# A change to a kernel

A Trainium2 kernel in raw Bass. Each change is traced through the code before it is run; then its result is given, and at the end why.

## The inputs

The reference program's inputs, by name, type and shape:

~~~text
L0_attn_a_x: float32 [4, 1024, 128]
L0_attn_a_wq: float32 [128, 128]
L0_attn_a_aq: float32 [16, 128]
L0_attn_a_bq: float32 [128, 16]
L0_attn_a_wk: float32 [128, 128]
L0_attn_a_ak: float32 [16, 128]
L0_attn_a_bk: float32 [128, 16]
L0_attn_a_wv: float32 [128, 128]
L0_attn_a_av: float32 [16, 128]
L0_attn_a_bv: float32 [128, 16]
L0_attn_a_wo: float32 [128, 128]
L0_attn_a_ao: float32 [16, 128]
L0_attn_a_bo: float32 [128, 16]
L0_attn_b_Wq: float32 [128, 128]
L0_attn_b_bq: float32 [128]
L0_attn_b_Wkd: float32 [128, 64]
L0_attn_b_bkd: float32 [64]
L0_attn_b_Wku: float32 [32, 256]
L0_attn_b_bku: float32 [256]
L0_attn_b_Wo: float32 [128, 128]
L0_attn_b_bo: float32 [128]
L0_ffn_router_w: float32 [8, 128]
L0_ffn_w1: float32 [8, 512, 128]
L0_ffn_w2: float32 [8, 128, 512]
~~~

## The kernel

This version passes the check below. Parts that the changes do not touch are left out, as marked.

~~~python
from contextlib import ExitStack
import concourse.bass as bass
from concourse import mybir
ALU = mybir.AluOpType
ACT = mybir.ActivationFunctionType
AX = mybir.AxisListType
F32 = mybir.dt.float32
BF16 = mybir.dt.bfloat16
U32 = mybir.dt.uint32
I32 = mybir.dt.int32
P = 128
D = 128
B = 4
S = 1024
NT = B * S
TILES = NT // P
H = 16
HD = D // H
EPS = 1e-5
NEG = -1e30
HG = 4
ROWG = 2
SLOTS = HG // ROWG
GROUPS = B * (H // HG)
QB = S // P
CH = 512
PARTS = 3
VW = 32
LARGE = [(0, 2), (1, 1), (2, 0), (0, 1), (1, 0), (0, 0)]
SMALL = [(1, 2), (2, 1), (2, 2)]
LROWS = len(LARGE) * HD
SROWS = len(SMALL) * HD
MROW = SROWS
AROWS = LROWS
E_N = 8
FF = 512
FC = FF // P
PAIRS = 2 * TILES
STEP = 8
UNROLL = 8
XTILES = -(-((PAIRS * P + E_N * (P - 1)) // P) // UNROLL) * UNROLL
UNITS = [(0, 0), (0, 3), (0, 2), (0, 1),
         (1, 0), (1, 1), (1, 2), (1, 3), (1, 7), (1, 6), (1, 5), (1, 4)]
NU = len(UNITS)
NDIAG = sum(j >= 4 * c for c, j in UNITS)
LAST = {c: max(u for u, (cc, _) in enumerate(UNITS) if cc == c) for c in (0, 1)}
LOW_KEYS_LAST = UNITS.index((1, 3))
PBUF = 4
LAG = 2
def unit_cols(u):
    c, j = UNITS[u]
    q0 = max(P * j, CH * c)
    return q0, CH * (c + 1) - q0
WAYS = 6
BY_DIAGONAL, BY_PAST = 3, 4
POSITIONS = (0, 2, 1, 3)
def max_steps():
    steps = []
    for half in range(2):
# ... lines 60 to 63 left out
        steps += [("diagonal", half, None, s) for s in range(SLOTS)]
    return steps
STEPS = max_steps()
BANKS = ROWG * len(STEPS)
LOW_STEPS = sum(half == 0 for _, half, _, _ in STEPS)
# ... lines 69 to 122 stand in the diff
class Norm:
    def __init__(self, nc, ctx, tag, x, xn, xnT, ident):
        sb = lambda n, s: ctx.enter_context(nc.sbuf_tensor(f"{tag}_{n}", s, F32))
        sem = lambda n: ctx.enter_context(nc.semaphore(f"{tag}_{n}"))
        self.nc, self.x, self.xn, self.xnT, self.ident = nc, x, xn, xnT, ident
        self.stats = sb("stats", [P, TILES, 6])
        self.mv = sb("mv", [P, TILES, 2])
        self.rstd = sb("rstd", [P, TILES])
        self.v, self.w = sb("v", [P, 4]), sb("w", [P, 4])
        self.bits = ctx.enter_context(nc.sbuf_tensor(f"{tag}_bits", [P, 4], I32))
        self.bank = [ctx.enter_context(nc.psum_tensor(f"{tag}_xT{i}", [P, CH], F32)) for i in range(2)]
        self.steps, self.xn_ready, self.xn_pool = sem("norm_steps"), sem("xn_ready"), sem("xn_pool")
        self.turned, self.copied = sem("turned"), sem("copied")
        self.sems = [self.steps, self.xn_ready, self.xn_pool, self.turned, self.copied]
    def normalise(self, dve, c, between=lambda i: None):
# ... lines 138 to 153 left out
        for i in range(NEWTON):
# ... lines 155 to 157 left out
            nc.vector.tensor_tensor(w, y, y, ALU.mult).then_inc(self.steps, 1)
            between(3 * i + 3)
            dve.wait_ge(self.steps, done + 1)
            nc.vector.scalar_tensor_tensor(out=w, in0=w, scalar=-0.5, in1=v, op0=ALU.mult,
                                           op1=ALU.mult).then_inc(self.steps, 1)
# ... lines 163 to 169 left out
    def scale(self, engine, c, tiles, done):
        for t in (4 * c + i for i in tiles):
            engine.tensor_scalar(self.xn[:, t, :], self.x[:, t, :], self.mv[:, t, 0:1], self.rstd[:, t:t + 1],
                                 ALU.subtract, ALU.mult).then_inc(done, 1)
# ... lines 174 to 179 left out
    def turn(self, pe, c):
        nc = self.nc
        self.wait_xn(pe, c + 1)
        if c >= 2:
            pe.wait_ge(self.copied, c - 1)
        for i in range(4):
            last = nc.tensor.transpose(self.bank[c % 2][:, i * P:(i + 1) * P], self.xn[:, 4 * c + i, :], self.ident[:])
        last.then_inc(self.turned, 1)
    def copy(self, act, c):
        act.wait_ge(self.turned, c + 1)
        self.nc.scalar.activation(self.xnT[:, c * CH:(c + 1) * CH], self.bank[c % 2][:], ACT.Copy).then_inc(self.copied, 1)
class Adder:
    def __init__(self, nc, ctx, tag, x, gate, y_dram, buffers):
        self.buffers = buffers
        sem = lambda n: ctx.enter_context(nc.semaphore(f"{tag}_{n}"))
        self.nc, self.x, self.gate, self.y_dram = nc, x, gate, y_dram
        self.y = [ctx.enter_context(nc.sbuf_tensor(f"{tag}_y{i}", [P, 2, 4, D], F32)) for i in range(self.buffers)]
        self.loaded = [sem(f"y_loaded{i}") for i in range(self.buffers)]
        self.scaled, self.first_added, self.added = sem("scaled"), sem("first_added"), sem("added")
        self.sems = [*self.loaded, self.scaled, self.first_added, self.added]
# ... lines 200 to 206 left out
    def scale(self, act, c):
        act.wait_ge(self.loaded[c % self.buffers], 32 * (c // self.buffers + 1))
        y = self.y[c % self.buffers]
        for i in range(4):
            self.nc.scalar.activation(y[:, 0, i, :], y[:, 0, i, :], ACT.Copy,
                                      scale=self.gate[:, 0, 4 * c + i:4 * c + i + 1]).then_inc(self.scaled, 1)
# ... lines 213 to 225 left out
    for row, parts in enumerate(products):
# ... lines 227 to 244 left out
def project(nc, tag, x, xn, xnT, ident, x_in, results, v_sb, k, loaded, wq, wk,
            wv, bq, bk, bv, latent, spent):
    N = NT // CH
    with ExitStack() as ctx:
        sb = lambda n, s, d: ctx.enter_context(nc.sbuf_tensor(f"{tag}_{n}", s, d))
        sem = lambda n: ctx.enter_context(nc.semaphore(f"{tag}_{n}"))
        ps = lambda n: [ctx.enter_context(nc.psum_tensor(f"{tag}_{n}{i}", [P, CH], F32)) for i in range(2)]
        qk_bank, v_bank, l_bank = ps("qk"), ps("v"), ps("l")
        parts = [sb(f"parts{i}", [P, PARTS, CH], BF16) for i in range(4)]
        rest = [sb(f"rest{i}", [P, CH], F32) for i in range(2)]
        gl = [sb(f"gl{i}", [64, CH], F32) for i in range(2)] if latent else None
        norm = Norm(nc, ctx, tag, x, xn, xnT, ident)
# ... lines 257 to 259 left out
        stored = [[sem(f"stored{s}_{i}") for i in range(2)] for s in range(2)]
# ... lines 261 to 387 left out
        def _(sp):
            for c in range(adder.buffers if adder else 0):
                adder.load(sp, c)
            for c in range(N):
                if c == 4:
                    for s in range(2):
                        for i in range(2):
                            sp.wait_ge(stored[s][i], 16 * STORES[s])
# ... lines 396 to 399 left out
                seq, half = divmod(c, S // CH)
                cols = slice(half * CH, (half + 1) * CH)
                for s, names in enumerate((("qL", "qS"), ("kL", "kS"))):
                    sp.wait_ge(third_done, 2 * c + s + 1)
                    for name, runs in zip(names, PLACES[s]):
                        for row, slot, n in runs:
                            sp.dma_start(k[name + "_dram"][seq, :, row:row + n, cols],
                                         parts[(2 * c + s) % 4][:, slot:slot + n, :]).then_inc(stored[s][c % 2], 16)
# ... lines 408 to 414 stand in the diff
    with ExitStack() as ctx:
        sb = lambda n, s, d: ctx.enter_context(nc.sbuf_tensor(f"{tag}_{n}", s, d))
        ps = lambda n, s: ctx.enter_context(nc.psum_tensor(f"{tag}_{n}", s, F32))
        sem = lambda n: ctx.enter_context(nc.semaphore(f"{tag}_{n}"))
        qL, qS, kL, kS, v = k["qL"], k["qS"], k["kL"], k["kS"], k["v"]
        prob = [sb(f"prob{i}", [P, HG, CH], F32) for i in range(PBUF)]
        ways = [sb(f"ways{i}", [P, ROWG, SLOTS, 4, WAYS], F32) for i in range(2)]
        mx = [sb(f"mx{i}", [P, ROWG, SLOTS * 4], F32) for i in range(2)]
        cut = [sb(f"cut{i}", [P, ROWG, PARTS, SLOTS * 4], BF16) for i in range(2)]
# ... lines 424 to 432 stand in the diff
        lo_loaded, hi_loaded = loaded
        v_set = sem("v_set")
        ring_ready, ring_free = sem("ring_ready"), sem("ring_free")
# ... lines 436 to 442 stand in the diff
            with eng.Fori(0, GROUPS // 2 - 1) as i:
                body(2 * i + 1, i, 1, False, False)
                body(2 * i + 2, i + 1, 0, False, False)
            body(GROUPS - 1, GROUPS // 2 - 1, 1, False, True)
        @block.sync
        def _(sp):
            def send(par, half):
                n = PARTS * SLOTS * 4
                for r in range(ROWG):
                    dst = qS[par][64 * r + MROW:64 * r + MROW + PARTS, half, :, :]
                    sp.dma_start(dst.rearrange("a s (i q) -> a (s i) q", q=P),
                                 mrow[half][n * r:n * (r + 1), :]).then_inc(m_loaded, 16)
            def load(g, par, half):
                load_group(nc, sp, k, loaded, g, par, half)
            load(1, 1, 0)
            load(1, 1, 1)
            sp.wait_ge(st_free, 1)
# ... lines 460 to 487 stand in the diff
        @block.gpsimd
        def _(pool):
# ... lines 490 to 496 stand in the diff
            def cut_max(n, half):
                parts = cut[half]
                pool.wait_ge(joined, n + 1)
                nc.gpsimd.tensor_tensor(parts[:, :, 0, :], mx[half][:], zero[:], ALU.add).then_inc(chain, 1)
                pool.wait_ge(chain, 3 * n + 1)
                nc.gpsimd.tensor_tensor(rest[:], mx[half][:], parts[:, :, 0, :], ALU.subtract).then_inc(chain, 1)
                pool.wait_ge(chain, 3 * n + 2)
                nc.gpsimd.tensor_tensor(parts[:, :, 1, :], rest[:], zero[:], ALU.add).then_inc(chain, 1)
                pool.wait_ge(chain, 3 * n + 3)
                nc.gpsimd.tensor_tensor(parts[:, :, 2, :], rest[:], parts[:, :, 1, :], ALU.subtract).then_inc(cut_done, 1)
            fill = pool.alloc_register(f"{tag}_fill")
            pool.reg_mov(fill, 0)
            nc.gpsimd.memset(zero[:], 0.0)
            values(0, 0)
# ... lines 511 to 517 stand in the diff
                            pool.wait_ge(pv_done, NU * g)
                        values(g + 1, 1 - par)
                    for what, x, y in ORDER[u]:
# ... lines 521 to 527 stand in the diff
                                                pattern=[[0, HG], [1, P]], channel_multiplier=-1
                                                ).then_inc(sel_done, 1)
# ... lines 530 to 552 stand in the diff
                        act.wait_ge(pv_done, NU * g + u - PBUF + 1)
                    for what, x, y in ORDER[u]:
                        if skipped((what, x, y), first, last):
                            continue
                        bank = (odd + at) % 2
                        if what == "scores":
                            act.wait_ge(st_ready, base + at + 1)
                            nc.scalar.activation(prob[u % PBUF][:, ROWG * x:ROWG * (x + 1), 0:n], st[bank][:, :, 0:n],
# ... lines 561 to 574 stand in the diff
            def maxima(par, step, at, bank):
                what, half, i, s = STEPS[step]
                q, kk, first = qL[par], kL[par], half * CH
                rows = [slice(64 * r, 64 * r + LROWS) for r in range(ROWG)]
                all64 = [slice(64 * r, 64 * r + 64) for r in range(ROWG)]
# ... lines 580 to 624 left out
            def st_wait(at):
                if not (isinstance(at, int) and at < 2):
                    pe.wait_ge(st_free, at - 1)
            def turn_max(n, half, at, bank):
                st_wait(at)
# ... lines 630 to 641 stand in the diff
                keys, queries = slice(j * P, (j + 1) * P), slice(q0 - c * CH, q0 - c * CH + n)
                st_wait(at)
                for r in range(ROWG):
                    rows = slice(64 * r, 64 * r + LROWS)
                    nc.tensor.matmul(st[bank][:, r, 0:n], kL[par][rows, s, keys], qL[par][rows, c, s, queries],
                                     start=True, stop=False, skip_group_check=True)
                for r in range(ROWG):
                    rows = slice(64 * r, 64 * r + AROWS)
                    last = nc.tensor.matmul(st[bank][:, r, 0:n], kS[par][rows, s, keys], qS[par][rows, c, s, queries],
                                            start=False, stop=True, skip_group_check=True)
                last.then_inc(st_ready, 1)
            def product(g, par, w, back, first, last):
                c, j = UNITS[w]
                q0, n = unit_cols(w)
                off = q0 - c * CH
                if w == 0:
                    pe.wait_ge(v_set, g + 1)
                if w in (0, LAST[0] + 1) and not (first and w == 0):
                    pe.wait_ge(o_copied, 2 * g + (w > 0))
# ... lines 661 to 670 stand in the diff
                                            skip_group_check=True)
                made.then_inc(pv_done, 1)
            pe.wait_ge(lo_loaded[0], NL)
            pe.wait_ge(hi_loaded[0], NL)
            for step in range(len(STEPS)):
                maxima(0, step, ROWG * step, ROWG * step % RING)
# ... lines 677 to 683 stand in the diff
                        if not last:
                            pe.wait_ge(lo_loaded[1 - par], NL * (nth + par + 1))
                    if u == LAST[0] + 1:
                        pe.wait_ge(m_loaded, NM * (2 * g + 2))
                    for what, x, y in ORDER[u]:
                        if skipped((what, x, y), first, last):
                            continue
                        bank = (odd + at) % 2
                        if what == "scores":
                            scores(par, u, x, base + at, bank)
                        elif what == "maxima":
                            if x == LOW_STEPS:
                                pe.wait_ge(hi_loaded[1 - par], NL * (nth + par + 1))
                            maxima(1 - par, x, BANKS * (g + 1) + ROWG * x, ROWG * x % RING)
                        elif what == "product":
                            back = u < LAG
                            if not (first and back):
# ... lines 701 to 713 stand in the diff
            def row_max(n, at, bank):
                what, half, i, s = STEPS[n // ROWG]
                r = n % ROWG
                dve.wait_ge(ring_ready, at + 1)
                to = ways[half]
                if what == "past":
                    dst, src = to[:, r, s, POSITIONS.index(i), BY_PAST:BY_PAST + 1], ring[bank][:]
                elif what == "across":
                    dst, src = to[:, r, :, POSITIONS.index(2), 0], ring[bank][:].rearrange("p (s k) -> p s k", s=SLOTS)
                else:
                    src = ring[bank][:].rearrange("p (t k) -> p t k", t=4)
                    if what == "diagonal":
                        dst = to[:, r, s, :, BY_DIAGONAL]
                    else:
                        last = POSITIONS.index(1) * WAYS + WAYS - 1
                        dst = to[:, r, s, :, :].rearrange("p i w -> p (i w)")[:, last:last + 4]
                nc.vector.tensor_reduce(dst, src, AX.X, ALU.max).then_inc(ring_free, 1)
            def join_max(half, seen):
                dve.wait_ge(ring_free, seen)
# ... lines 733 to 747 stand in the diff
            for n in range(BANKS):
                row_max(n, n, n % RING)
                if n == LOW_BANKS - 1:
# ... lines 751 to 814 stand in the diff
                    for i in range(4):
                        t = 4 * m + i
                        last = nc.tensor.matmul(logit_bank[m % 2][:, i, :], xnT[:, t * P:(t + 1) * P], router,
                                                start=True, stop=True)
# ... lines 819 to 839 stand in the diff
                if bo is not None and n < N:
                    for t in range(4 * n, 4 * n + 4):
# ... lines 842 to 847 stand in the diff
                if i == 0:
                    dve.wait_ge(logits_made, c + 1)
                    nc.vector.tensor_copy(logits[:, 4 * c:4 * c + 4, :], logit_bank[c % 2][:]).then_inc(logits_got, 1)
                elif i < 5:
                    t = 4 * c + i - 1
                    dve.wait_ge(logits_got, c + 1)
                    nc.vector.max(top[:, t, :], logits[:, t, :]).then_inc(tops, 1)
                elif i < 9:
                    t = 4 * c + i - 5
                    dve.wait_ge(tops, t + 1)
                    nc.vector.max_index(at[:, t, :], top[:, t, :], logits[:, t, :]).then_inc(at_done, 1)
            for n in range(N + LAGGING):
                if n < N:
                    dve.wait_ge(made, n + 1)
                    if bo is not None:
                        dve.wait_ge(biased, 4 * n + 4)
                    xs = x[:, 4 * n:4 * n + 4, :]
                    nc.vector.tensor_tensor(xs, o_bank[n % 2][:].rearrange("p (i d) -> p i d", d=D), xs,
                                            ALU.add).then_inc(added, 1)
                    dve.wait_ge(added, n + 1)
                    norm.normalise(dve, n, (lambda i: top_of(n - LAGGING, i)) if n >= LAGGING else (lambda i: None))
# ... lines 869 to 876 stand in the diff
                             xn[:, c * QB:(c + 1) * QB, :]).then_inc(xn_out, 16)
            sp.wait_ge(xn_out, 16 * B)
def route(nc, tag, top, at, k, gate, take, give, tile_expert):
    with ExitStack() as ctx:
        sb = lambda n, s, d=F32: ctx.enter_context(nc.sbuf_tensor(f"{tag}_{n}", s, d))
        ps = lambda n, s: ctx.enter_context(nc.psum_tensor(f"{tag}_{n}", s, F32))
        sem = lambda n: ctx.enter_context(nc.semaphore(f"{tag}_{n}"))
        before = ps("before", [P, E_N, PAIRS])
        total = ps("total", [P, E_N, PAIRS])
        inverse_parts = ps("inverse", [P, 2, XTILES])
# ... lines 887 to 894 left out
        ntile, end, shift = sb("ntile", [P, E_N]), sb("end", [P, E_N]), sb("shift", [P, E_N])
# ... lines 896 to 905 left out
        inverse = sb("inverse_sum", [P, XTILES])
        spare, pair0, wrap = sb("spare", [P, XTILES]), sb("pair0", [P, XTILES]), sb("wrap", [P, XTILES])
        exp_done, small = sem("exp_done"), sem("small")
        hot_done, counted = sem("hot_done"), sem("counted")
        placed = sem("placed")
        rows_hot, tiles_hot, mixed = sem("rows_hot"), sem("tiles_hot"), sem("mixed")
        token_id = sem("token_id")
        tile_id = [sem("tile_id_pool"), sem("tile_id_dve")]
# ... lines 914 to 1034 left out
    N = XTILES // UNROLL
    G0, P0 = 2 * N * turn_no, N * turn_no
    with ExitStack() as ctx:
        sb = lambda n, s, d=F32: ctx.enter_context(nc.sbuf_tensor(f"{tag}_{n}", s, d))
        sem = lambda n: ctx.enter_context(nc.semaphore(f"{tag}_{n}"))
        ps = lambda n: [ctx.enter_context(nc.psum_tensor(f"{tag}_{n}{i}", [P, CH], F32)) for i in range(2)]
        t_bank, h_bank, y_bank = ps("t"), ps("h"), ps("y")
# ... lines 1042 to 1048 left out
        indexed, turned, xT_ready, w_ready = sem("indexed"), sem("turned"), sem("xT_ready"), sem("w_ready")
# ... lines 1050 to 1098 left out
            def turn(j, r):
                t = UNROLL * j + r
                if not (isinstance(j, int) and t < 2):
                    pe.wait_ge(xT_ready, t - 1)
                pe.wait_ge(gathered[r % XB], 16 * (2 * j + r // XB + 1 + G0))
                nc.tensor.transpose(t_bank[r % 2][:, 0:P], xg[r % XB][:], ident[:]).then_inc(turned, 1)
# ... lines 1105 to 1178 left out
    N = TILES // 4
# ... lines 1180 to 1205 left out
def hybrid_block(nc, a, out):
    with ExitStack() as ctx:
        sb = lambda n, s, d=F32: ctx.enter_context(nc.sbuf_tensor(n, s, d))
        x = sb("x", [P, TILES, D])
        xn = sb("xn", [P, TILES, D])
        xnT = sb("xnT", [P, NT])
        ident = sb("ident", [P, P])
# ... lines 1213 to 1224 left out
        top, at = sb("top", [P, TILES, 8]), sb("at", [P, TILES, 8], U32)
# ... lines 1226 to 1230 left out
        router = sb("router", [P, E_N])
        wA = {n: sb(f"wA_{n}", [P, D]) for n in "qkvo"}
        lora_a = {n: sb(f"lora_a_{n}", [16, D]) for n in "qkvo"}
        lora_b = {n: sb(f"lora_b_{n}", [16, D]) for n in "qkvo"}
        b_wq, b_wo = sb("b_wq", [P, D]), sb("b_wo", [P, D])
        b_wkd, b_wku = sb("b_wkd", [P, 64]), sb("b_wku", [64, 2 * D])
        b_bq, b_bk, b_bkd = sb("b_bq", [P, 1]), sb("b_bk", [P, 1]), sb("b_bkd", [64, 1])
# ... lines 1238 to 1244 stand in the diff
        xn_dram = nc.dram_tensor("xn_rows", (NT, D), F32).ap()
        y_dram = nc.dram_tensor("expert_rows", (2 * NT + XTILES * P, D), F32).ap()
        x_in = [ctx.enter_context(nc.semaphore(f"x_in{c}")) for c in range(B)]
        loaded = [[[ctx.enter_context(nc.semaphore(f"loaded_{layer}{half}{par}")) for par in range(2)]
                   for half in range(2)] for layer in "ab"]
        later_in = ctx.enter_context(nc.semaphore("later_in"))
        bias = a["bku"]
        later = [(router[:], a["router"]), (b_wq[:], a["b_wq"]), (b_wo[:], a["b_wo"]),
                 (b_wkd[:], a["b_wkd"]), (b_wku[0:32, :], a["b_wku"]), (b_wku[32:64, :], a["b_wku"]),
                 (b_bq[:], a["bq"].unsqueeze(1)), (b_bk[:], bias[0:D].unsqueeze(1)),
                 (b_bkd[:], a["bkd"].unsqueeze(1)), (b_bv[:], bias[D:2 * D].partition_broadcast(P)),
                 (b_bo[:], a["bo"].partition_broadcast(P)), (w1[:], a["w1"]), (w2[:], a["w2"])]
        gathered = [ctx.enter_context(nc.semaphore(f"gathered{i}")) for i in range(4)]
        put = [ctx.enter_context(nc.semaphore(f"put{i}")) for i in range(UNROLL)]
        consts = {"ident": ident, "ident_bf": ident_bf, "mask": mask, "pick": pick, "earlier": earlier, "all_ones": all_ones,
# ... lines 1260 to 1265 stand in the diff
            w_in, c0, folded, lora_done = sem("w_in"), sem("c0"), sem("folded"), sem("lora_done")
            c1, padded = sem("c1"), sem("padded")
            spent = [w_in, c0, c1, padded, folded, lora_done]
            bank = c2.enter_context(nc.psum_tensor("fold", [P, 4, D], F32))
            block = c2.enter_context(nc.Block())
# ... lines 1271 to 1276 left out
            def _(act):
                for m in "qkvo":
                    for dst, src in ((wA[m], a["wT_" + m]), (lora_a[m], a["la_" + m]), (lora_b[m], a["lb_" + m])):
                        act.dma_start(dst[:], src).then_inc(w_in, 16)
            @block.gpsimd
            def _(pool):
# ... lines 1283 to 1303 left out
                nc.gpsimd.affine_select(out=pick[:, 0, 0:64], in_=pick[:, 0, 0:64], compare_op=ALU.not_equal, fill=1.0,
                                        base=0, pattern=[[-1, 64]], channel_multiplier=1).then_inc(c0, 1)
                pool.wait_ge(c0, 5)
                nc.gpsimd.affine_select(out=pick[:, 0, 0:64], in_=pick[:, 0, 0:64], compare_op=ALU.not_equal, fill=1.0,
                                        base=-64, pattern=[[-1, 64]], channel_multiplier=1).then_inc(c0, 1)
# ... lines 1309 to 1312 left out
                nc.gpsimd.tensor_copy(ident_bf[:], ident[:]).then_inc(c0, 1)
                nc.gpsimd.tensor_copy(count_up_bf[:], count_up[:]).then_inc(c0, 1)
                nc.gpsimd.tensor_copy(count_steps[:], count_up[:].unsqueeze(2).broadcast_to([P, P, STEP])).then_inc(c0, 1)
                for i in range(2):
                    nc.gpsimd.memset(v[i][:, :, :, HD:HD + 1], 1.0).then_inc(padded, 1)
                    nc.gpsimd.memset(v[i][:, :, :, HD + 1:VW], 0.0).then_inc(padded, 1)
# ... lines 1319 to 1325 left out
            def _(dve):
                for i in range(2):
                    nc.vector.memset(qS[i][:], 0.0).then_inc(padded, 1)
                    nc.vector.memset(kS[i][:], -1.0).then_inc(padded, 1)
                dve.wait_ge(lora_done, 1)
                for n, m in enumerate("qkvo"):
                    nc.vector.scalar_tensor_tensor(out=wA[m][:], in0=bank[:, n, :], scalar=1.0 / 16, in1=wA[m][:],
                                                   op0=ALU.mult, op1=ALU.add).then_inc(folded, 1)
# ... lines 1334 to 1348 stand in the diff
def kernel(**inputs):
    import numpy as np
    import concourse.bacc as bacc
    from concourse.bass_utils import run_bass_kernel_spmd
    def get(n):
# ... lines 1354 to 1361 left out
    arrays.update(
        w1=w1.transpose(2, 0, 1),
        w2=w2.reshape(w2.shape[0], w2.shape[1], 4, 128).transpose(3, 0, 2, 1),
        router=get("L0_ffn_router_w").T,
# ... lines 1366 to 1378 left out
~~~

## The check

Each version is built for the chip and then run in the instruction-level simulator with its race detector on. The run must end, and the outputs must be finite and agree with the reference within bounds. A version can fail by a data race, a semaphore race, a deadlock, NaN or inf, wrong values, a read of memory that it has not written, or a refusal by the build. The simulator fills memory that was never written with NaN and refuses most reads of bytes that still belong to an earlier tile.

## Change 1, to the kernel above

~~~diff
--- before.py
+++ after.py
@@ -69,54 +69,57 @@
 LOW_BANKS = ROWG * LOW_STEPS
 RING = 3
 assert BANKS % RING == 0
+BODY = (
+    "scores maxima scores product maxima",
+    "scores turn1 maxima product copy scores maxima",
+    "scores product maxima scores",
+    "scores maxima scores product",
+    "scores maxima scores product maxima",
+    "scores scores maxima product copy turn0 maxima",
+    "scores maxima scores product maxima",
+    "scores scores maxima product",
+    "scores maxima product scores",
+    "scores maxima product scores maxima",
+    "scores product scores maxima",
+    "scores scores maxima product",
+)
 def plan():
-    made = []
-    for u in range(NU):
-        w = (u - LAG) % NU
-        n, m = unit_cols(u)[1], unit_cols(w)[1]
-        first, product, second = ("scores", 0, 0), ("product", w, 0), ("scores", 1, 0)
-        items = [first, second, product]
-        for item in items:
-            made.append((u, item, n if item[0] == "scores" else 2 * m + 160))
-    total = sum(cost for *_, cost in made)
-    order, step, at = [[] for _ in range(NU)], 0, 0
-    for u, item, cost in made:
-        order[u].append(item)
-        if (u, item) == (1, ("scores", 0, 0)):
-            order[u].append(("turn", 1, 0))
-        at += cost
-        while step < len(STEPS) and at >= (step + 0.5) * 0.96 * total / len(STEPS) - cost / 2:
-            order[u].append(("maxima", step, 0))
-            step += 1
-            if at < (step + 0.5) * 0.96 * total / len(STEPS):
-                break
-    assert step == len(STEPS)
+    order, step = [], 0
+    for u, body in enumerate(BODY):
+        items, pair, w = [], 0, (u - LAG) % NU
+        for what in body.split():
+            if what == "scores":
+                items.append((what, pair, 0))
+                pair += 1
+            elif what == "maxima":
+                items.append((what, step, 0))
+                step += 1
+            elif what == "product":
+                items.append((what, w, 0))
+            elif what == "copy":
+                items.append((what, UNITS[w][0], int(u < LAG)))
+            else:
+                items.append(("turn", 1, 0) if what == "turn1" else ("turn", 0, 1))
+        order.append(items)
     order[0].append(("parts", 1, 0))
-    order[5].append(("parts", 0, 1))
-    order[6].append(("turn", 0, 1))
-    for c, back in ((1, 1), (0, 0)):
-        u = (LAST[c] + LAG) % NU
-        order[u].insert(1 + order[u].index(("product", LAST[c], 0)), ("copy", c, back))
-        order[u + 1].append(("out", c, back))
-        order[u + 2].append(("norm", c, back))
+    order[4].append(("parts", 0, 1))
     return order
 ORDER = plan()
-USES = ("scores", "turn", "out")
+assert sum(what == "maxima" for items in ORDER for what, *_ in items) == len(STEPS)
+USES = ("scores", "turn")
 def skipped(item, first, last):
     what, x, y = item
-    return (first and what in ("copy", "out", "norm") and y == 1) or (
+    return (first and what == "copy" and y == 1) or (
         last and (what == "maxima" or (what in ("parts", "turn") and y == 1)))
-def uses(first, last):
+def uses(last):
     return [(what, x if what != "scores" else (u, x)) for u, items in enumerate(ORDER) for what, x, y in items
-            if what in USES and not skipped((what, x, y), first, last)]
-PER_GROUP = len(uses(False, False))
-assert PER_GROUP % 2 == 0 and len(uses(True, False)) == PER_GROUP - 1
-def use_base(g, first):
-    return 1 if first else PER_GROUP * g
-def use_at(what, x, first, last):
-    return uses(first, last).index((what, x))
-def use_bank(what, x, first, last):
-    return (use_base(0, first) + use_at(what, x, first, last)) % 2
+            if what in USES and not skipped((what, x, y), False, last)]
+PER_GROUP = len(uses(False))
+assert PER_GROUP % 2 == 0
+def use_base(g):
+    return 1 + PER_GROUP * g
+def use_at(what, x, last):
+    return uses(last).index((what, x))
 NEWTON = 3
 POOL_TILES = 1
 NORM_STEPS = 11 + 3 * NEWTON
@@ -408,7 +411,42 @@
             for s in range(2):
                 for i in range(2):
                     sp.wait_ge(stored[s][i], 16 * STORES[s] * (N // 2))
-def attention(nc, tag, v_sb, ctx_sb, k, loaded, later, later_in, spent):
+class Results:
+    def __init__(self, nc, ctx, tag, k):
+        sem = lambda n: ctx.enter_context(nc.semaphore(f"{tag}_{n}"))
+        self.nc, self.o_dram, self.r_dram = nc, k["o_dram"], k["r_dram"]
+        self.cT, self.spread, self.sums, self.inverse = k["cT"], k["spread"], k["sums"], k["inverse"]
+        self.o_copied, self.stored, self.inverted = sem("o_copied"), sem("o_stored"), sem("inverted")
+        self.sums_in, self.inverse_out = sem("sums_in"), sem("inverse_out")
+        self.rows_in = sem("rows_in")
+        self.scaled = sem("o_scaled")
+    def store(self, sp, oT, g, c):
+        sp.wait_ge(self.o_copied, 2 * g + c + 1)
+        dst = bass.AP(self.o_dram.tensor, g * (P * S) + c * CH, [[S, P], [1, CH]])
+        sp.dma_start(dst, oT[:]).then_inc(self.stored, 16)
+    def fetch_sums(self, sp, b):
+        sp.wait_ge(self.stored, 16 * 2 * (H // HG) * (b + 1))
+        src = bass.AP(self.o_dram.tensor, (b * H * VW + HD) * S, [[VW * S, H], [P, S // P], [1, P]])
+        sp.dma_start(self.sums[:, b, :], src).then_inc(self.sums_in, 16)
+    def invert(self, dve, first, end):
+        dve.wait_ge(self.sums_in, 16 * end)
+        self.nc.vector.reciprocal(self.inverse[:, first:end, :], self.sums[:, first:end, :]).then_inc(self.inverted, end - first)
+    def put_inverse(self, sp, b):
+        sp.wait_ge(self.inverted, b + 1)
+        sp.dma_start(bass.AP(self.r_dram.tensor, b * H * S, [[P, P], [1, P]]), self.inverse[:, b, :]
+                     ).then_inc(self.inverse_out, 16)
+    def fetch_rows(self, sp, b):
+        sp.dma_start(self.cT[:, b * S:(b + 1) * S], bass.AP(self.o_dram.tensor, b * H * VW * S, [[VW * S, H], [S, HD], [1, S]])
+                     ).then_inc(self.rows_in, 16)
+    def fetch_inverse(self, sp, b, put):
+        sp.wait_ge(self.inverse_out, 16 * put)
+        sp.dma_start(self.spread[:, b * S:(b + 1) * S], bass.AP(self.r_dram.tensor, b * H * S, [[S, H], [0, HD], [1, S]])
+                     ).then_inc(self.rows_in, 16)
+    def scale(self, eng, engine, n):
+        eng.wait_ge(self.rows_in, 32 * (B - 1 if n < 2 * (B - 1) else B))
+        cols = slice(n * CH, (n + 1) * CH)
+        engine.tensor_tensor(self.cT[:, cols], self.cT[:, cols], self.spread[:, cols], ALU.mult).then_inc(self.scaled, 1)
+def attention(nc, tag, v_sb, results, k, loaded, later, later_in, spent):
     SCALE = float(HD) ** -0.5
     MPARTS = ROWG * PARTS * SLOTS * 4
     NM = ROWG * 16
@@ -424,9 +462,7 @@
         zero = sb("zero", [P, ROWG, SLOTS * 4], F32)
         rest = sb("rest", [P, ROWG, SLOTS * 4], F32)
         mrow = [sb(f"mrow{i}", [MPARTS, P], BF16) for i in range(2)]
-        oT = sb("oT", [P, CH], F32)
-        turned_o = [sb(f"turned_o{i}", [P, 4, HG, VW], F32) for i in range(2)]
-        rec = [sb(f"rec{i}", [P, 4, HG], F32) for i in range(2)]
+        oT = [sb(f"oT{i}", [P, CH], F32) for i in range(2)]
         st = [ps(f"st{i}", [P, ROWG, CH]) for i in range(2)]
         ring = [ps(f"ring{i}", [P, CH]) for i in range(RING)]
         pv = ps("pv", [P, CH])
@@ -436,7 +472,7 @@
         joined, chain, cut_done = sem("joined"), sem("chain"), sem("cut_done")
         ways_set, m_loaded = sem("ways_set"), sem("m_loaded")
         st_ready, st_free, sel_done, pv_done = sem("st_ready"), sem("st_free"), sem("sel_done"), sem("pv_done")
-        o_copied, rec_done, normed = sem("o_copied"), sem("rec_done"), sem("normed")
+        o_copied = results.o_copied
         block = ctx.enter_context(nc.Block())
         def groups(eng, body):
             body(0, 0, 0, True, False)
@@ -460,28 +496,38 @@
             send(0, 0)
             for dst, src in later:
                 sp.dma_start(dst, src).then_inc(later_in, 16)
-            def step(g, par, first, last):
-                base = use_base(g, first)
-                sp.wait_ge(st_free, base + use_at("turn", 1, first, last) + 1)
+            def step(g, par, first, last, half_done=lambda: None):
+                sp.wait_ge(st_free, use_base(g) + use_at("turn", 1, last) + 1)
                 send(par, 1)
-                if last:
-                    return
-                sp.wait_ge(st_free, base + use_at("turn", 0, first, last) + 1)
-                send(1 - par, 0)
+                if not first:
+                    results.store(sp, oT[1], g - 1, 1)
+                half_done()
+                results.store(sp, oT[0], g, 0)
+                if not last:
+                    sp.wait_ge(st_free, use_base(g) + use_at("turn", 0, last) + 1)
+                    send(1 - par, 0)
             def step_and_load(g, par, first):
                 step(g, par, first, False)
-                base = use_base(g, first)
-                sp.wait_ge(st_ready, base + use_at("scores", (LOW_KEYS_LAST, SLOTS - 1), first, False) + 1)
+                sp.wait_ge(st_ready, use_base(g) + use_at("scores", (LOW_KEYS_LAST, SLOTS - 1), False) + 1)
                 load(g + 2, par, 0)
-                sp.wait_ge(st_ready, base + use_at("scores", (NU - 1, SLOTS - 1), first, False) + 1)
+                sp.wait_ge(st_ready, use_base(g) + use_at("scores", (NU - 1, SLOTS - 1), False) + 1)
                 load(g + 2, par, 1)
+            def sums():
+                for b in range(B - 1):
+                    results.fetch_sums(sp, b)
             step_and_load(0, 0, True)
             with sp.Fori(0, GROUPS // 2 - 2) as i:
                 step_and_load(2 * i + 1, 1, False)
                 step_and_load(2 * i + 2, 0, False)
             step_and_load(GROUPS - 3, 1, False)
             step(GROUPS - 2, 0, False, False)
-            step(GROUPS - 1, 1, False, True)
+            step(GROUPS - 1, 1, False, True, sums)
+            for b in range(B - 1):
+                results.put_inverse(sp, b)
+            for b in range(B - 1):
+                results.fetch_rows(sp, b)
+                results.fetch_inverse(sp, b, B - 1)
+            results.store(sp, oT[1], GROUPS - 1, 1)
             sp.wait_ge(m_loaded, 2 * GROUPS * NM)
             if later:
                 sp.wait_ge(later_in, 16 * len(later))
@@ -490,7 +536,7 @@
             for s in spent:
                 nc.gpsimd.sem_clear(s)
             spent[:] = [v_set, ring_ready, ring_free, joined, chain, cut_done, ways_set, m_loaded, st_ready, st_free,
-                        sel_done, pv_done, o_copied, rec_done, normed]
+                        sel_done, pv_done]
             def values(g, par):
                 nc.gpsimd.tensor_copy(v[par][:, :, :, 0:HD],
                                       v_sb[:, g, :, :].rearrange("p t (h d) -> p t h d", d=HD)).then_inc(v_set, 1)
@@ -511,7 +557,7 @@
             pool.wait_ge(v_set, 1)
             cut_max(0, 0)
             def body(g, nth, par, first, last):
-                base = use_base(g, first)
+                base = use_base(g)
                 for u, (c, j) in enumerate(UNITS):
                     if u == 6 and not last:
                         if not first:
@@ -521,7 +567,7 @@
                         if what == "parts" and not skipped((what, x, y), first, last):
                             cut_max(2 * (g + y) + x, x)
                     if j >= 4 * c:
-                        pool.wait_ge(st_free, base + use_at("scores", (u, SLOTS - 1), first, last) + 1)
+                        pool.wait_ge(st_free, base + use_at("scores", (u, SLOTS - 1), last) + 1)
                         pool.reg_mul(fill, fill, 2)
                         diag = prob[u % PBUF][:, :, 0:P]
                         nc.gpsimd.affine_select(out=diag, in_=diag, compare_op=ALU.is_ge, fill=fill, base=0,
@@ -530,23 +576,19 @@
             groups(pool, body)
         @block.scalar
         def _(act):
-            def copy_out(g, c):
+            def copy_out(g, c, first):
                 act.wait_ge(pv_done, NU * g + LAST[c] + 1)
-                nc.scalar.activation(oT[:], pv[:], ACT.Copy).then_inc(o_copied, 1)
+                if not first:
+                    act.wait_ge(results.stored, 16 * (2 * g + (1 if c else -1)))
+                nc.scalar.activation(oT[c][:], pv[:], ACT.Copy).then_inc(o_copied, 1)
             def copy_max(n, half, at, bank):
                 act.wait_ge(st_ready, at + 1)
                 if not (isinstance(n, int) and n < 2):
                     act.wait_ge(m_loaded, NM * (n - 1))
                 nc.scalar.activation(mrow[half][:], st[bank][0:MPARTS, 0, 0:P], ACT.Copy).then_inc(st_free, 1)
-            def copy_turned(g, c, at, bank, early):
-                act.wait_ge(st_ready, at + 1)
-                if not early:
-                    act.wait_ge(normed, 2 * g + c - 1)
-                nc.scalar.activation(turned_o[c][:].rearrange("p i h w -> p (i h w)"), st[bank][:, 0, :],
-                                     ACT.Copy).then_inc(st_free, 1)
             copy_max(0, 0, 0, 0)
             def body(g, nth, par, first, last):
-                base, at, odd = use_base(g, first), 0, use_base(0, first) % 2
+                base, at, odd = use_base(g), 0, use_base(0) % 2
                 for u in range(NU):
                     _, n = unit_cols(u)
                     if not (first and u < PBUF):
@@ -561,14 +603,11 @@
                                                  ACT.Exp, scale=SCALE).then_inc(st_free, 1)
                         elif what == "turn":
                             copy_max(2 * (g + y) + x, x, base + at, bank)
-                        elif what == "out":
-                            copy_turned(g - y, x, base + at, bank, first)
                         elif what == "copy":
-                            copy_out(g - y, x)
+                            copy_out(g - y, x, first and x == 0)
                         at += what in USES
                 if last:
-                    copy_out(g, 1)
-                    copy_turned(g, 1, base + at, (odd + at) % 2, False)
+                    copy_out(g, 1, False)
             groups(act, body)
         @block.tensor
         def _(pe):
@@ -630,12 +669,6 @@
                 pe.wait_ge(cut_done, n + 1)
                 nc.tensor.matmul(st[bank][0:MPARTS, 0, 0:P], cut[half][:].rearrange("p r a x -> p (r a x)"),
                                  k["ident_bf"][:], start=True, stop=True).then_inc(st_ready, 1)
-            def turn_out(g, c, at, bank):
-                st_wait(at)
-                pe.wait_ge(o_copied, 2 * g + c + 1)
-                for i in range(4):
-                    last = nc.tensor.transpose(st[bank][:, 0, i * P:(i + 1) * P], oT[:, i * P:(i + 1) * P], k["ident"][:])
-                last.then_inc(st_ready, 1)
             def scores(par, u, s, at, bank):
                 c, j = UNITS[u]
                 q0, n = unit_cols(u)
@@ -661,10 +694,8 @@
                 if j >= 4 * c:
                     d = sum(jj >= 4 * cc for cc, jj in UNITS[:w + 1])
                     pe.wait_ge(sel_done, NDIAG * g + d)
-                elif back:
-                    pe.wait_ge(st_free, use_base(g, False) + use_at("scores", (w, SLOTS - 1), False, False) + 1)
                 else:
-                    pe.wait_ge(st_free, use_base(g, first) + use_at("scores", (w, SLOTS - 1), first, last) + 1)
+                    pe.wait_ge(st_free, use_base(g) + use_at("scores", (w, SLOTS - 1), last and not back) + 1)
                 for h in range(HG):
                     made = nc.tensor.matmul(pv[VW * h:VW * (h + 1), off:off + n], v[par][:, j, h, :],
                                             prob[w % PBUF][:, h, 0:n], start=(j == 0), stop=True,
@@ -677,7 +708,7 @@
                 if step == LOW_STEPS + 3:
                     turn_max(0, 0, 0, 0)
             def body(g, nth, par, first, last):
-                base, at, odd = use_base(g, first), 0, use_base(0, first) % 2
+                base, at, odd = use_base(g), 0, use_base(0) % 2
                 for u, (c, j) in enumerate(UNITS):
                     if u == 0:
                         pe.wait_ge(m_loaded, NM * (2 * g + 1))
@@ -701,13 +732,10 @@
                                 product(g - back, (1 - par) if back else par, x, back, first, last)
                         elif what == "turn":
                             turn_max(2 * (g + y) + x, x, base + at, bank)
-                        elif what == "out":
-                            turn_out(g - y, x, base + at, bank)
                         at += what in USES
                 if last:
                     for w in range(NU - LAG, NU):
                         product(g, par, w, False, first, last)
-                    turn_out(g, 1, base + at, (odd + at) % 2)
             groups(pe, body)
         @block.vector
         def _(dve):
@@ -733,15 +761,6 @@
                 out = mx[half][:].rearrange("p r (s b a) -> p (r s) a b", s=SLOTS, a=2)
                 partial = ways[half][:].rearrange("p r s (a b) w -> p (r s) a b w", a=2)
                 nc.vector.tensor_reduce(out, partial, AX.X, ALU.max).then_inc(joined, 1)
-            def norm_out(g, c, at):
-                dve.wait_ge(st_free, at + 1)
-                o = turned_o[c]
-                nc.vector.reciprocal(rec[c][:], o[:, :, :, HD]).then_inc(rec_done, 1)
-                dve.wait_ge(rec_done, 2 * g + c + 1)
-                dst = ctx_sb[:, g, 4 * c:4 * c + 4, :]
-                nc.vector.tensor_tensor(dst.rearrange("p i (h d) -> p i h d", d=HD), o[:, :, :, 0:HD],
-                                        rec[c][:].unsqueeze(3).broadcast_to([P, 4, HG, HD]),
-                                        ALU.mult).then_inc(normed, 1)
             for half in range(2):
                 nc.vector.memset(ways[half][:], -3e38).then_inc(ways_set, 1)
             dve.wait_ge(ways_set, 2)
@@ -751,64 +770,50 @@
                     join_max(0, LOW_BANKS)
             join_max(1, BANKS)
             def body(g, nth, par, first, last):
-                base = use_base(g, first)
                 for u in range(NU):
                     for what, x, y in ORDER[u]:
-                        if skipped((what, x, y), first, last):
-                            continue
-                        if what == "maxima":
+                        if what == "maxima" and not last:
                             for n in range(ROWG * x, ROWG * (x + 1)):
                                 row_max(n, BANKS * (g + 1) + n, n % RING)
                                 if n == LOW_BANKS - 1:
                                     join_max(0, BANKS * (g + 1) + LOW_BANKS)
                                 elif n == BANKS - 1:
                                     join_max(1, BANKS * (g + 2))
-                        elif what == "norm":
-                            norm_out(g - y, x, base + use_at("out", x, first, last))
                 if last:
-                    norm_out(g, 1, base + len(uses(first, last)))
+                    results.invert(dve, 0, B - 1)
+                    for n in range(2 * (B - 1)):
+                        results.scale(dve, nc.vector, n)
             groups(dve, body)
-def close_attention(nc, tag, ctx_sb, x, xn, xnT, xn_dram, wo, bo, router, top, at, ident):
+def close_attention(nc, tag, results, x, xn, xnT, xn_dram, wo, bo, router, top, at, ident):
     N = TILES // 4
     with ExitStack() as ctx:
         sem = lambda n: ctx.enter_context(nc.semaphore(f"{tag}_{n}"))
         ps = lambda n: [ctx.enter_context(nc.psum_tensor(f"{tag}_{n}{i}", [P, CH], F32)) for i in range(2)]
-        t_bank, o_bank = ps("t"), ps("o")
-        cT = [ctx.enter_context(nc.sbuf_tensor(f"{tag}_cT{i}", [P, CH], F32)) for i in range(2)]
-        rows = [ctx.enter_context(nc.sbuf_tensor(f"{tag}_rows{i}", [P, 4, D], F32)) for i in range(2)]
+        o_bank = ps("o")
         logit_bank = [ctx.enter_context(nc.psum_tensor(f"{tag}_logits{i}", [P, 4, E_N], F32)) for i in range(2)]
         logits = ctx.enter_context(nc.sbuf_tensor(f"{tag}_logits", [P, TILES, E_N], F32))
         norm = Norm(nc, ctx, tag, x, xn, xnT, ident)
-        gathered = sem("gathered")
-        turned, copied, made, added, biased = sem("ctx_turned"), sem("ctx_copied"), sem("made"), sem("added"), sem("biased")
+        made, added, biased = sem("made"), sem("added"), sem("biased")
         logits_made, logits_got, tops, at_done, xn_out = (sem("logits_made"), sem("logits_got"), sem("tops"),
                                                           sem("at_done"), sem("xn_out"))
         block = ctx.enter_context(nc.Block())
         LAGGING = 2
         @block.tensor
         def _(pe):
-            for n in range(N + 3):
+            for n in range(N + 2):
                 if n < N:
-                    pe.wait_ge(gathered, n + 1)
+                    pe.wait_ge(results.scaled, n + 1)
                     if n >= 2:
-                        pe.wait_ge(copied, n - 1)
+                        pe.wait_ge(added, n - 1)
                     for i in range(4):
-                        last = nc.tensor.transpose(t_bank[n % 2][:, i * P:(i + 1) * P], rows[n % 2][:, i, :],
-                                                   ident[:])
-                    last.then_inc(turned, 1)
-                if 0 <= n - 1 < N:
-                    m = n - 1
-                    pe.wait_ge(copied, m + 1)
-                    if m >= 2:
-                        pe.wait_ge(added, m - 1)
-                    for i in range(4):
-                        last = nc.tensor.matmul(o_bank[m % 2][:, i * P:(i + 1) * P], cT[m % 2][:, i * P:(i + 1) * P],
+                        t = 4 * n + i
+                        last = nc.tensor.matmul(o_bank[n % 2][:, i * P:(i + 1) * P], results.cT[:, t * P:(t + 1) * P],
                                                 wo, start=True, stop=True)
                     last.then_inc(made, 1)
+                if 0 <= n - 1 < N:
+                    norm.turn(pe, n - 1)
                 if 0 <= n - 2 < N:
-                    norm.turn(pe, n - 2)
-                if 0 <= n - 3 < N:
-                    m = n - 3
+                    m = n - 2
                     pe.wait_ge(norm.copied, m + 1)
                     if m >= 2:
                         pe.wait_ge(logits_got, m - 1)
@@ -819,21 +824,8 @@
                     last.then_inc(logits_made, 1)
         @block.scalar
         def _(act):
-            for n in range(N + 2):
-                if n < N:
-                    if n >= 2:
-                        act.wait_ge(turned, n - 1)
-                    seq, half = divmod(n, S // CH)
-                    groups = ctx_sb[:, seq * (H // HG):(seq + 1) * (H // HG), 4 * half:4 * half + 4, :]
-                    nc.scalar.activation(rows[n % 2][:].rearrange("p k (g w) -> p k g w", w=HG * HD),
-                                         groups.rearrange("p g k w -> p k g w"), ACT.Copy).then_inc(gathered, 1)
-                if 0 <= n - 2 < N:
-                    norm.copy(act, n - 2)
-                if n < N:
-                    act.wait_ge(turned, n + 1)
-                    if n >= 2:
-                        act.wait_ge(made, n - 1)
-                    nc.scalar.activation(cT[n % 2][:], t_bank[n % 2][:], ACT.Copy).then_inc(copied, 1)
+            for n in range(N):
+                norm.copy(act, n)
         @block.gpsimd
         def _(pool):
             for n in range(N + 1):
@@ -842,6 +834,9 @@
                         nc.gpsimd.tensor_tensor(x[:, t, :], x[:, t, :], bo[:], ALU.add).then_inc(biased, 1)
                 if n >= 1:
                     norm.help(pool, n - 1)
+                if n == 3:
+                    for last in (N - 2, N - 1):
+                        results.scale(pool, nc.gpsimd, last)
         @block.vector
         def _(dve):
             def top_of(c, i):
@@ -869,8 +864,14 @@
                 else:
                     for i in range(9):
                         top_of(n - LAGGING, i)
+                if n == 1:
+                    results.invert(dve, B - 1, B)
         @block.sync
         def _(sp):
+            results.fetch_sums(sp, B - 1)
+            results.put_inverse(sp, B - 1)
+            results.fetch_rows(sp, B - 1)
+            results.fetch_inverse(sp, B - 1, B)
             for c in range(B):
                 norm.wait_xn(sp, 2 * (c + 1))
                 sp.dma_start(xn_dram[c * S:(c + 1) * S, :].rearrange("(t p) d -> p t d", p=P),
@@ -1238,7 +1239,9 @@
         b_bv, b_bo = sb("b_bv", [P, D]), sb("b_bo", [P, D])
         large = {n: nc.dram_tensor(f"{n}_parts", (B, D, len(LARGE), S), BF16).ap() for n in ("qL", "kL")}
         small = {n: nc.dram_tensor(f"{n}_parts", (B, D, len(SMALL), S), BF16).ap() for n in ("qS", "kS")}
-        by_group = xnT[:].rearrange("p (g t w) -> p g t w", g=GROUPS, t=QB)
+        o_dram = nc.dram_tensor("attention_rows", (GROUPS, P, S), F32).ap()
+        r_dram = nc.dram_tensor("attention_sums", (B, H, S), F32).ap()
+        sums, inverse = sb("sums", [P, B, P]), sb("inverse", [P, B, P])
         qL, qS = ([sb(f"{n}{i}", [P, 2, SLOTS, CH], BF16) for i in range(2)] for n in ("qL", "qS"))
         kL, kS = ([sb(f"{n}{i}", [P, SLOTS, S], BF16) for i in range(2)] for n in ("kL", "kS"))
         v = [sb(f"v{i}", [P, QB, HG, VW]) for i in range(2)]
@@ -1260,6 +1263,9 @@
                   "count_up": count_up, "by_tile": by_tile, "count_up_bf": count_up_bf,
                   "count_steps": count_steps, "token_no": token_no, "spare_row": spare_row,
                   "ones_row": ones_row, "qL": qL, "qS": qS, "kL": kL, "kS": kS, "v": v}
+        consts.update(o_dram=o_dram, r_dram=r_dram, sums=sums, inverse=inverse, cT=xnT[:],
+                      spread=xn[:].rearrange("p t d -> p (t d)"))
+        results = [Results(nc, ctx, layer, consts) for layer in "ab"]
         consts.update({n + "_dram": d for n, d in (*large.items(), *small.items())})
         with ExitStack() as c2:
             sem = lambda n: c2.enter_context(nc.semaphore(n))
@@ -1334,15 +1340,15 @@
         with nc.sbuf_tensor("v_sb", [P, GROUPS, QB, HG * HD], F32) as v_sb:
             project(nc, "pa", x, xn, xnT, ident, x_in, None, v_sb, consts, loaded[0],
                     wA["q"][:], wA["k"][:], wA["v"][:], None, None, None, None, spent)
-            attention(nc, "aa", v_sb, by_group, consts, loaded[0], later, later_in, spent)
-        close_attention(nc, "oa", by_group, x, xn, xnT, xn_dram, wA["o"][:], None, router[:], top, at, ident)
+            attention(nc, "aa", v_sb, results[0], consts, loaded[0], later, later_in, spent)
+        close_attention(nc, "oa", results[0], x, xn, xnT, xn_dram, wA["o"][:], None, router[:], top, at, ident)
         route(nc, "ra", top, at, consts, gate, take, give, tile_expert)
         experts(nc, "ea", xn_dram, y_dram, take, give, tile_expert, w1, w2, ident, gathered, put, 0)
         with nc.sbuf_tensor("v_sb2", [P, GROUPS, QB, HG * HD], F32) as v_sb:
             project(nc, "pb", x, xn, xnT, ident, None, (gate, y_dram), v_sb, consts, loaded[1],
                     b_wq[:], b_wku[:, 0:D], b_wku[:, D:2 * D], b_bq[:, 0:1], b_bk[:, 0:1], b_bv, {"wkd": b_wkd, "bkd": b_bkd}, spent)
-            attention(nc, "ab", v_sb, by_group, consts, loaded[1], [], later_in, spent)
-        close_attention(nc, "ob", by_group, x, xn, xnT, xn_dram, b_wo[:], b_bo, router[:], top, at, ident)
+            attention(nc, "ab", v_sb, results[1], consts, loaded[1], [], later_in, spent)
+        close_attention(nc, "ob", results[1], x, xn, xnT, xn_dram, b_wo[:], b_bo, router[:], top, at, ident)
         route(nc, "rb", top, at, consts, gate, take, give, tile_expert)
         experts(nc, "eb", xn_dram, y_dram, take, give, tile_expert, w1, w2, ident, gathered, put, 1)
         close(nc, x, gate, y_dram, out)
~~~

### Trace

1. Hunks in order.
- `BODY` replaces cost pacing in `plan()`; `out`/`norm` items go; `use_base(g) = 1 + PER_GROUP*g`.
- New class `Results`: seven semaphores per layer; `o_dram`, `r_dram`, `sums`, `inverse`, `cT`, `spread`.
- `attention`: `oT` becomes two buffers; `turned_o`, `rec`, `rec_done`, `normed` go. SP stores `oT` to DRAM; ACT copies under `results.stored`; PE loses `turn_out`; DVE ends with `invert` and six `scale`s.
- `close_attention`: context transposes go; PE reads `results.cT`; Pool scales chunks 6 and 7; DVE inverts the last sequence; SP fetches it.
- `hybrid_block`: `cT` is `xnT`, `spread` is `xn`; new DRAM and SBUF tensors.

2. Plan counts. Maxima per unit are 2,2,1,1,2,2,2,1,1,2,1,1 = 18. Lines 60 to 63 are left out, but the kinds (diagonal 2, below 2 and across 1 per half, past 8) fit 5 + 13 = 18 and `BANKS` = 36, divisible by 3. Uses: 24 scores and 2 turns give 26, even. Does the bank parity hold? `odd` is 1 and the base is 1, 27, 53..., all odd; the prologue turn holds index 0. In the last group the skipped `turn 0` lowers later positions, and PE, ACT and Pool all count with `last`. Agreement holds.

3. Maxima chain. Step 4 falls in u2, so `join_max(0, ...)` runs there; Pool cuts at u4; PE turns at u5 behind `cut_done`. Step 17 is in u11; Pool cuts half 1 at the next u0; the turn is at u1. Could `cut[0]` be rewritten while PE reads it? The rewrite waits `joined`, which follows PE maxima issued after the earlier turn, and the Trainium skill (TensorE page) says matmuls complete in program order. `hi_loaded` is awaited at step 5 in u3; that load was issued after group g-1's last scores. No cycle appears.

4. Single `pv` bank. w=0 (u2) waits `o_copied` 2g, supplied by the copy at u1; w=4 (u6) waits 2g+1, supplied at u5. `copy` at u1 has w=11, so c=1, y=1; at u5 w=3, so c=0. In group 0 the u1 copy is skipped, as are the back products. Closed.

5. `oT` reuse. Stores run (0,0),(0,1),(1,0)..., index 2g+c. ACT waits `16 * (2 * g + (1 if c else -1))`. For (0,0), `first` omits the wait. (0,1) waits 16: exactly one store is issued, so the count proves it. (1,0) waits 16 again, already met on ACT, and `oT[0]` is free. (1,1) waits 48 with three issued. (15,1) waits 496, and (15,0) is issued by the last `step` before SP reaches anything dependent on that copy. Can a later DMA fill an earlier count? Each c=1 wait covers every store issued up to then, since (g,1) itself depends on that copy. No mixed increments remain.

6. SP order. `step` sends half 1 after turn 1, stores (g-1,1) after `o_copied` 2g, stores (g,0) after 2g+1 (u5), then waits turn 0, which ACT does after that copy. PE's `m_loaded` wait at u4 depends only on the first send. In the last step `sums` waits up to 384; thirty stores are issued, and ACT's copy of (14,1) had already demanded 464, so indexes 0 to 28 are landed. Rows and sums read landed DRAM.

7. Layout. PSUM row is 32h+d, so DRAM row 32*(16b+head)+d, and the sum is at d=8, where `v` is 1.0. `fetch_sums` starts at `(b * H * VW + HD) * S` with 16 x 8 x 128: partition is head*8+block. `put_inverse` writes linear head*1024+block*128+q, which is [H, S]. `fetch_inverse` repeats each head 8 times by step 0 on the source, which the Trainium skill permits for a source. `fetch_rows` gives partition head*8+d, the order that `wo` expects. The 3-D to 2-D shape pairing is already used by `send` (dst [3,8,128], src 24 rows).

8. Counts in the tail. `sums_in` 48 with three fetches; one reciprocal increments `inverted` by 3; puts wait 1, 2, 3. `inverse_out` 48 with three puts; `rows_in` 96 with six DMAs. Then close: `stored` 512, `sums_in` 64, `inverted` 4, `inverse_out` 64, `rows_in` 128. Every threshold is either all the DMAs issued or already passed. An increment of 3 is the odd one: the skill's constraint line speaks of compute increments of 1, and no printed compute line uses another. Whether a builder would refuse it is not shown.

9. Aliases. In attention nothing printed touches `xn` or `xnT` other than these fetches and scales; `by_group` is gone. In close, norm writes `xn` chunk c only after `made` c+1, which needs `scaled` c+1, so `spread` chunk c is consumed. `norm.copy` overwrites `xnT` chunk c only after `turned`, later than PE's read of `cT` chunk c. The DMA for b=3 touches chunks 6 and 7 only, whose norm needs `scaled` 7 and 8. The scale operands are float32 SBUF on both engines, with equal start partitions.

10. Deadlock in close. PE n=0,1 need `scaled` 1,2, met. DVE n=1 finishes normalising, then waits `sums_in` 64, which needs only SP and landed stores. SP's put then needs that invert. Pool at n=3 waits 128, after help(2); DVE n=1 does not need it. PE n=6 waits `scaled` 7 from Pool. Logits: PE n makes m=n-2 after turn(n-1), which needs DVE n-1 only; DVE n consumes n-2. At n=9 both sides finish chunk 7. `o_bank` waits `added`; norm and logits banks keep their waits. No cycle.

11. Is `oT[1]` freed with its last store in flight? SP issues store (15,1) and then waits only `m_loaded` and `later_in`. The names allocated in close are about 3 KiB (logits 1024 bytes, stats 768, mv 256, rstd 128 and small ones). `v_sb`, 16 KiB, was allocated before attention's tensors and is released too, so in stack order these land below `oT`. Close's SP waits 512, before route. The allocator's order is not printed; in stack order it closes.

12. Space. PSUM in attention: 4 + 3 + 1 = 8 banks; in close 6. SBUF grows by 4 KiB globally, attention gives back about 2 KiB; the total cannot be formed. Seven lasting semaphores per layer replace six scoped ones.

13. Weighing. No certain fault was met. The riskiest new access is `fetch_rows`/`scale` on `xnT` and `xn` under the later norm, closed by `pe.wait_ge(results.scaled, n + 1)`. Remaining doubt is the increment of 3, the register offset in `bass.AP`, and the late store of `oT[1]`. The forecast is that it passes.

Verdict before the run: it passes the check (chance of passing: 73 in 100).

### Result

The version passed the check. It also gave the right result on a Trainium2 chip.

## Why change 1 passed

A near version failed with a semaphore race:

~~~text
SemaphoreRace: DVE (I-4156) waits for semaphore $128 a_sums_in >= 16, which can be met by SP (I-1258) (incremented it to 16) and also by SP (I-1262) (incremented it to 48): on hardware the wait may pass after either.
~~~

From that version to this one (the hunks that bear on the fault; 3 others are left out):

~~~diff
--- before.py
+++ after.py
@@ -428,7 +429,7 @@
         src = bass.AP(self.o_dram.tensor, (b * H * VW + HD) * S, [[VW * S, H], [P, S // P], [1, P]])
         sp.dma_start(self.sums[:, b, :], src).then_inc(self.sums_in, 16)
-    def invert(self, dve, b):
-        dve.wait_ge(self.sums_in, 16 * (b + 1))
-        self.nc.vector.reciprocal(self.inverse[:, b, :], self.sums[:, b, :]).then_inc(self.inverted, 1)
+    def invert(self, dve, first, end):
+        dve.wait_ge(self.sums_in, 16 * end)
+        self.nc.vector.reciprocal(self.inverse[:, first:end, :], self.sums[:, first:end, :]).then_inc(self.inverted, end - first)
     def put_inverse(self, sp, b):
         sp.wait_ge(self.inverted, b + 1)
@@ -436,12 +437,12 @@
                      ).then_inc(self.inverse_out, 16)
     def fetch_rows(self, sp, b):
-        cols = slice(b * S, (b + 1) * S)
-        sp.dma_start(self.cT[:, cols], bass.AP(self.o_dram.tensor, b * H * VW * S,
-                                               [[VW * S, H], [S, HD], [1, S]])).then_inc(self.rows_in, 16)
-        sp.wait_ge(self.inverse_out, 16 * (b + 1))
-        sp.dma_start(self.spread[:, cols], bass.AP(self.r_dram.tensor, b * H * S, [[S, H], [0, HD], [1, S]])
+        sp.dma_start(self.cT[:, b * S:(b + 1) * S], bass.AP(self.o_dram.tensor, b * H * VW * S, [[VW * S, H], [S, HD], [1, S]])
+                     ).then_inc(self.rows_in, 16)
+    def fetch_inverse(self, sp, b, put):
+        sp.wait_ge(self.inverse_out, 16 * put)
+        sp.dma_start(self.spread[:, b * S:(b + 1) * S], bass.AP(self.r_dram.tensor, b * H * S, [[S, H], [0, HD], [1, S]])
                      ).then_inc(self.rows_in, 16)
     def scale(self, eng, engine, n):
-        eng.wait_ge(self.rows_in, 32 * (n // 2 + 1))
+        eng.wait_ge(self.rows_in, 32 * (B - 1 if n < 2 * (B - 1) else B))
         cols = slice(n * CH, (n + 1) * CH)
         engine.tensor_tensor(self.cT[:, cols], self.cT[:, cols], self.spread[:, cols], ALU.mult).then_inc(self.scaled, 1)
@@ -526,4 +527,5 @@
             for b in range(B - 1):
                 results.fetch_rows(sp, b)
+                results.fetch_inverse(sp, b, B - 1)
             results.store(sp, oT[1], GROUPS - 1, 1)
             sp.wait_ge(m_loaded, 2 * GROUPS * NM)
@@ -779,6 +781,5 @@
                                     join_max(1, BANKS * (g + 2))
                 if last:
-                    for b in range(B - 1):
-                        results.invert(dve, b)
+                    results.invert(dve, 0, B - 1)
                     for n in range(2 * (B - 1)):
                         results.scale(dve, nc.vector, n)
~~~

The easiest place to break was the set of shared DMA counts in the tail. The three `fetch_sums` calls add 16 each to `sums_in`. Their waits on `stored` (128, 256, 384) are already met, so all three loads can be in flight together.

The near version waited `16 * (b + 1)`, starting at 16. The message says that wait can be met by I-1258 or by I-1262, which it shows taking the count to 48. The Trainium skill's DMA page gives the rule: when DMAs in flight share a semaphore, a later DMA's early engine completions can fill an earlier count, and only the full count shows that all data has landed. Passing could therefore leave `sums[:, 0, :]` partly stale.

The passing version has `dve.wait_ge(self.sums_in, 16 * end)` with `end` 3, so 48, the total of the three fetches issued. The fourth fetch is issued in `close_attention`, and its wait is 64. The same edit changes the other two counts: `fetch_inverse` waits 48 with three puts issued, and `scale` waits 96 with six loads issued, or 128 with all eight. The near version's waits on `inverse_out` and `rows_in` had the same shape and would likely be refused too; not run.

`stored` escapes because each wait on it either covers all stores issued so far or follows an equal or higher count already reached.

The trace in hindsight. The forecast was right. Step 8 decided it: it checked every tail threshold against the DMAs issued, the property the near version lacks. Steps 5 and 6 did the same for `stored`.

Step 11 is false in "about 3 KiB": logits 1024, stats 768, mv 256, rstd 128 and the three small tensors 48 make 2224 bytes. Its placement of those names below `oT` rests on a guess about the allocator, and step 2's kinds of maxima rest on left-out lines. Step 10's "needs DVE n-1 only" is too narrow: `turn` also waits `copied`, which ACT raises, from chunk 2 on, and the lines of its `wait_xn` are left out; its finding of no cycle stands with the pass. The pass, with the right result on the chip, settles the `end - first` increment of 3 and the register offset in `bass.AP` as accepted. It does not by itself show why the late `oT[1]` store is safe.

To carry over. When several DMAs that increment one semaphore are issued without waiting between them, check that each wait equals the total issued so far, with any later one issued only behind that wait or behind that count, or follows an equal or higher count that the waiting engine already knows to be reached; a wait for one transfer's share can be met by another's increments.
